# A change to a kernel

A Trainium2 kernel in raw Bass. Each change is traced through the code before it is run; then its result is given, and at the end why.

## The inputs

From the reference program:

~~~python
kernel_name = 'mk_adaln_d1_jaxref_r8_479349'
_drawn_inputs = setup_inputs
def setup_inputs(seed: int=0):
    np.random.seed(seed)
    _w = jnp.asarray
    def _L0_attn_setup():
        import jax, jax.numpy as jnp
        import numpy as np
        B, S, H = (4, 256, 256)
        key = jax.random.key(seed)
        k1, k2, k3 = jax.random.split(key, 3)
        xav_qkv = float(np.sqrt(6.0 / (H + 3 * H)))
        xav_out = float(np.sqrt(6.0 / (H + H)))
        return {'hidden_states': jax.random.normal(k1, (B, S, H), dtype=jnp.float32), 'w_qkv': jax.random.uniform(k2, (3 * H, H), minval=-xav_qkv, maxval=xav_qkv, dtype=jnp.float32), 'b_qkv': jnp.zeros((3 * H,), dtype=jnp.float32), 'w_out': jax.random.uniform(k3, (H, H), minval=-xav_out, maxval=xav_out, dtype=jnp.float32), 'b_out': jnp.zeros((H,), dtype=jnp.float32)}
    _L0_attn_in = _L0_attn_setup()
    def _L0_ffn_setup():
        import jax, jax.numpy as jnp
        import numpy as np
        GROUP_SIZE = 64
        def ternary_quant(w_fp32, g=GROUP_SIZE):
            w = w_fp32.astype(jnp.bfloat16)
            w_g = w.reshape(-1, g)
            scale = jnp.clip(jnp.mean(jnp.abs(w_g), axis=-1, keepdims=True), 1e-08, None)
            q = jnp.clip(jnp.round(w_g / scale), -1, 1)
            w_hat = (q * scale).reshape(w.shape)
            return w + jax.lax.stop_gradient(w_hat - w)
        def rms_norm(x):
            eps = jnp.finfo(x.dtype).eps.astype(jnp.float32)
            xf = x.astype(jnp.float32)
            inv = jax.lax.rsqrt(jnp.mean(xf * xf, axis=-1, keepdims=True) + eps)
            return (xf * inv).astype(x.dtype)
        key = jax.random.key(seed)
        k1, k2, k3 = jax.random.split(key, 3)
        B, S, D = (2, 256, 256)
        H = 4 * D
        x = jax.random.normal(k1, (B, S, D), dtype=jnp.float32).astype(jnp.bfloat16)
        w_gate_up = jax.random.normal(k2, (2 * H, D), dtype=jnp.float32) * 0.02
        w_proj = jax.random.normal(k3, (D, H), dtype=jnp.float32) * 0.02
        return {'x': x, 'w_gate_up': w_gate_up, 'w_proj': w_proj}
    _L0_ffn_in = _L0_ffn_setup()
    _L0_c = _w((lambda *s: np.random.randn(*s).astype(np.float32) * 0.05)(2, 256))
    _L0_wmod = _w((lambda *s: np.random.randn(*s).astype(np.float32) * 0.05)(256, 6 * 256) * 256 ** (-0.5))
    _d = {'L0_attn_hidden_states': _L0_attn_in['hidden_states'], 'L0_attn_w_qkv': _L0_attn_in['w_qkv'], 'L0_attn_b_qkv': _L0_attn_in['b_qkv'], 'L0_attn_w_out': _L0_attn_in['w_out'], 'L0_attn_b_out': _L0_attn_in['b_out'], 'L0_ffn_w_gate_up': _L0_ffn_in['w_gate_up'], 'L0_ffn_w_proj': _L0_ffn_in['w_proj'], 'L0_c': _L0_c, 'L0_wmod': _L0_wmod}
    _x0 = _d['L0_attn_hidden_states']
    _d['L0_attn_hidden_states'] = jax.random.normal(jax.random.fold_in(jax.random.key(seed), 1), (2, 512, 256), dtype=_x0.dtype)
    del _x0
    return _d
def setup_inputs(seed=0):
    import zlib
    import numpy as np
    out = dict(_drawn_inputs(seed))
    spreads = {'L0_attn_b_qkv': (0.0, 0.333), 'L0_attn_b_out': (0.0, 0.338)}
    factors = {}
    for name, (base, spread) in spreads.items():
        noise = np.random.default_rng([zlib.crc32(name.encode()), seed]).standard_normal(out[name].shape)
        drawn = base * np.exp(spread * noise) if base else spread * noise
        out[name] = jnp.asarray(drawn.astype(out[name].dtype))
    for name, factor in factors.items():
        out[name] = (out[name] * factor).astype(out[name].dtype)
    return out
~~~

## The kernel

This version passes the check below. Parts that the changes do not touch are left out, as marked.

~~~python
import concourse.bass as bass
from concourse import mybir
from contextlib import ExitStack
F32 = mybir.dt.float32
F32R = mybir.dt.float32r
BF16 = mybir.dt.bfloat16
FP16 = mybir.dt.float16
ALU = mybir.AluOpType
ACT = mybir.ActivationFunctionType
AX = mybir.AxisListType
P = 128
B, S, D = 2, 512, 256
HID = 4 * D
TB = S // P
NT = B * TB
DC = D // P
HT = HID // P
GROUP = 64
CH = 1024
NG = CH // GROUP
GU_CHUNKS = 2 * HID * D // (P * CH)
PR_CHUNKS = D * HID // (P * CH)
NCH = GU_CHUNKS + PR_CHUNKS
CT = HT // PR_CHUNKS
STAGE = 4
WARM = [7, 3]
SCALE = 1.0 / 16.0
LN_EPS = 1e-5
RMS_EPS = 2.0 ** -23
MIN_SCALE = 1.0011717677116394e-08
MAGIC = 1.5 * 2.0 ** 23
SPLIT = 1.0 + 2.0 ** -9
SA, CA, GA, SB, CB, GB = range(6)
RATIO_STEPS = 6
# ... lines 35 to 61 stand in the diff
        _ORDER += [("z2T", 1, 0, 4), ("z2T", 1, 1, 5)]
    if _u in W_T_AFTER_HIDDEN:
# ... lines 64 to 66 left out
for _n in range(NT):
# ... lines 68 to 77 left out
def build(nc, x_d, wqkv_d, bqkv_d, wout_d, bout_d, wgu_d, wpr_d, c_d, wmod_d, out_d):
    ctx = ExitStack()
    with ctx:
        attention = ExitStack()
        def sb(name, shape, dt=F32, scope=ctx):
            return scope.enter_context(nc.sbuf_tensor(name, shape, dt))
        def sem(name):
            return ctx.enter_context(nc.semaphore(name))
# ... lines 86 to 96 left out
        modc = sb("modc", [P, 6, DC, B])
        gabs = sb("gabs", [P, DC, B])
        gsgn = sb("gsgn", [P, DC, B])
        cbo = sb("cbo", [P, DC])
# ... lines 101 to 103 left out
        gaB = sb("gaB_sb", [P, B, D])
        gcbB = sb("gcbB_sb", [P, B, D])
# ... lines 106 to 111 stand in the diff
        mv = sb("mv", [P, NT, 2])
        stats2 = sb("stats2", [P, NT, 6])
        mv2 = sb("mv2", [P, NT, 2])
# ... lines 115 to 119 left out
        rowmax = sb("rowmax", [P, NT])
        smax = sb("smax", [P, NT])
        nbias = sb("nbias", [P, NT])
        rsum = sb("rsum", [P, NT])
        rinv = sb("rinv", [P, NT])
# ... lines 125 to 127 left out
        wq = sb("wq", [P, NCH, CH], BF16)
        gsum = sb("gsum", [P, NCH, NG])
        gscale = sb("gscale", [P, NCH, NG], BF16)
        ginv = sb("ginv", [P, NCH, NG])
        quant = sb("quant", [P, 2, CH], FP16)
# ... lines 133 to 152 stand in the diff
        sg = sb("sg", [P, 2, S])
        g32 = sb("g32", [P, 2, S])
# ... lines 155 to 160 left out
        d_x = [sem(f"d_x{k}") for k in range(2 * B)]
        d_wqk, d_wv, d_wout = sem("d_wqk"), sem("d_wv"), sem("d_wout")
        d_modA, d_modG, d_modB = sem("d_modA"), sem("d_modG"), sem("d_modB")
        d_w = [sem(f"d_w{k}") for k in range(NCH)]
# ... lines 165 to 167 left out
        s_dve = sem("s_dve")
# ... lines 169 to 176 left out
        s_cbo = sem("s_cbo")
        s_res = sem("s_res")
# ... lines 179 to 203 stand in the diff
        s_tern = sem("s_tern")
        s_wT = sem("s_wT")
# ... lines 206 to 214 left out
        def written(eng, *use):
            k, n = USES[use]
            eng.wait_ge(bank_written[k], n + 1)
            return bank[k]
        def reader_done(name, *at):
            if name in ("S", "PT", "PV", "V", "gate", "up", "Y", "ms"):
# ... lines 221 to 227 stand in the diff
                    "woT": (s_woT, 1), "vecs": (s_vecs, 1), "M": (s_M, 1), "cbo": (s_cbo, 1),
                    "gaB": (s_B, 1), "gcbB": (s_B, 2), "gbB": (s_B, 3)}[name]
# ... lines 230 to 233 left out
        def _(sp):
# ... lines 235 to 238 left out
            def load_x(b):
                for half in range(2):
                    i = TB // 2 * half
                    sp.dma_start(x[:, b * TB + i:b * TB + i + 2, :].rearrange("p i d -> p (i d)"),
                                 x_v[b, :, i * D:(i + 2) * D]).then_inc(d_x[2 * b + half], 16)
# ... lines 244 to 250 left out
            sp.dma_start(wmod[:, :, 2 * D:3 * D], wmod_v[:, :, 2 * D:3 * D]).then_inc(d_modG, 16)
# ... lines 252 to 270 left out
        def _(pool):
# ... lines 272 to 280 left out
            def link(ins):
                chain[0] += 1
                ins.then_inc(s_pool, 1)
                pool.wait_ge(s_pool, chain[0])
# ... lines 285 to 290 left out
            def add_bias(n):
                pool.wait_ge(s_B, 2)
                pool.wait_ge(s_z, n + 1)
                pool.tensor_tensor(x[:, n, :], x[:, n, :], gcbB[:, n // TB, :], ALU.add).then_inc(s_xb, 1)
            def rstd2_of(n):
                pool.wait_ge(s_mv2, n + 1)
# ... lines 297 to 303 left out
            def straight_through(k, step):
                w, t = wq[:, QORDER[k], :], what[:, k % 2, :]
                if step == 0:
                    pool.wait_ge(s_what, k + 1)
                    pool.tensor_tensor(t, t, w, ALU.subtract).then_inc(s_tern, 1)
# ... lines 309 to 332 stand in the diff
                ins = pool.tensor_tensor(acc[:, b, :], acc[:, b, :], sq[:, u % 2, :], ALU.add)
                ins.then_inc(s_acc, 1)
# ... lines 335 to 337 left out
            rms_of(1)
        @block.scalar
# ... lines 340 to 358 stand in the diff
                ins.then_inc(s_B, 1)
            def exponentials(n):
                ps = written(act, "S", n)
                act.wait_ge(s_nb, n + 1)
                if n >= 2:
                    written(act, "PT", n - 2)
                ins = act.activation(prob[:, n % 2, :], ps[:, :], ACT.Exp, bias=nbias[:, n:n + 1],
                                     scale=SCALE, accum_out=rsum[:, n:n + 1])
                ins.then_inc(s_prob, 1)
            def prob_t(n):
# ... lines 369 to 390 stand in the diff
                    dst = wguT[:, c, :, :, :].rearrange("p d t h -> p (d t h)")
                    ins = act.activation(dst, ps, ACT.Copy)
                else:
                    oc = c - GU_CHUNKS
                    ins = act.activation(wprT[:, :, oc * P:(oc + 1) * P],
# ... lines 396 to 435 stand in the diff
                    act.wait_ge(s_g, u - 1)
                ins = act.activation(sg[:, u % 2, :], ps[:, :], ACT.Silu)
                ins.then_inc(s_sg, 1)
            def halves(u):
                c, b, t = HIDDEN[u]
                act.wait_ge(s_g, u + 1)
                act.activation(ghi[:, b, c * CT + t, :], g32[:, u % 2, :], ACT.Copy).then_inc(s_ghi, 1)
                if c * CT + t == 0:
                    dst = acc[:, b, :]
                else:
                    dst = sq[:, u % 2, :]
                    if u >= 3:
                        act.wait_ge(s_acc, added(u - 2))
                act.activation(dst, g32[:, u % 2, :], ACT.Square).then_inc(s_sq, 1)
            silu(0)
            for u in range(1, len(HIDDEN) + 1):
                if u - 2 in W_T_AFTER_HIDDEN:
                    w_t(QORDER[len(W_T_AFTER) + W_T_AFTER_HIDDEN.index(u - 2)])
# ... lines 454 to 469 stand in the diff
                    if i % 2 == 0:
# ... lines 471 to 476 left out
            def normalise(b):
                dve.wait_ge(s_rstd, b + 1)
                for n in range(b * TB, b * TB + TB):
                    dve.tensor_scalar(z[:, n, :], x[:, n, :], mv[:, n, 0:1], rstd[:, n:n + 1],
                                      ALU.subtract, ALU.mult).then_inc(s_z, 1)
# ... lines 482 to 494 left out
            def values(n):
                ps = written(dve, "V", n)
# ... lines 497 to 557 stand in the diff
                                      ps[:, 0:(last - first) * DC * B])
                ins.then_inc(s_mod, 1)
                dve.wait_ge(s_mod, part + 1)
                if ready is not None:
# ... lines 562 to 572 stand in the diff
            dve.wait_ge(s_ec, 1)
            link(dve.tensor_scalar(e1[:, :, :], ec[:, :, :], 1.0, None, ALU.add))
            link(dve.reciprocal(rc[:, :, :], e1[:, :, :]))
# ... lines 576 to 599 stand in the diff
            for oc in range(DC):
# ... lines 601 to 635 stand in the diff
                dve.wait_ge(s_sg, u + 1)
# ... lines 637 to 642 left out
            def rest(u):
                c, b, t = HIDDEN[u]
                dve.wait_ge(s_ghi, u + 1)
                dve.tensor_tensor(glo[:, b, c * CT + t, :], g32[:, u % 2, :],
                                  ghi[:, b, c * CT + t, :].bitcast(F32), ALU.subtract).then_inc(s_glo, 1)
            def mean_squares(b):
                ps = written(dve, "ms", b)
                dve.tensor_scalar(msq[:, b * TB:b * TB + TB], ps[:, 0:TB], 1.0 / HID, RMS_EPS,
                                  ALU.mult, ALU.add).then_inc(s_msq, 1)
            product(0)
            for u in range(1, len(HIDDEN) + 1):
# ... lines 654 to 661 stand in the diff
                b = n // TB
                ps = written(dve, "Y", n)
                if n % TB == 0:
                    dve.wait_ge(s_rms, b + 1)
                dve.scalar_tensor_tensor(y[:, n % 2, :], ps[:, 0:D], rms[:, n:n + 1], gbB[:, b, :],
                                         ALU.mult, ALU.mult).then_inc(s_y, 1)
# ... lines 668 to 670 left out
                dve.tensor_tensor(x[:, n, :], x[:, n, :], y[:, n % 2, :], ALU.add).then_inc(s_out, 1)
        @block.tensor
        def _(pe):
            def take(*use):
                k, n = USES[use]
                if n:
                    pe.wait_ge(*reader_done(*BEFORE[use]))
                return bank[k]
            def done(ins, *use):
                ins.then_inc(bank_written[USES[use][0]], 1)
            def z_t(name, b, dc, ready):
                ps = take(name, b, dc)
                for i in range(TB):
                    pe.wait_ge(ready, b * TB + i + 1)
# ... lines 685 to 687 left out
            def modulation(name, first, last):
                ps = take(name)
                for s in range((last - first) * DC):
                    col = first * D + s * P
                    for k in range(2):
# ... lines 693 to 712 stand in the diff
                ins = pe.matmul(ps[:, :], ones[:, :], src[:, :, :].rearrange("p s q -> p (s q)"),
                                start=True, stop=True)
                done(ins, name)
# ... lines 716 to 726 stand in the diff
                for k in range(TB):
                    ins = pe.transpose(ps[:, k * P:(k + 1) * P], prob[:, n % 2, k * P:(k + 1) * P], ident[:, :])
                done(ins, "PT", n)
# ... lines 730 to 741 stand in the diff
                for j in range(CH // P):
                    if c < GU_CHUNKS:
                        dc, t = j // CT, j % CT
                        src = wq[:, c, t * D + dc * P:t * D + (dc + 1) * P]
                    else:
                        half, t = j // CT, j % CT
                        src = wq[:, c, half * P * CT + t:(half + 1) * P * CT:CT]
                    ins = pe.transpose(ps[:, j * P:(j + 1) * P], src, identb[:, :])
                done(ins, "wT", c)
# ... lines 751 to 790 left out
                                       ident[:, :])
# ... lines 792 to 811 stand in the diff
                    ins = pe.matmul(ps[:, oc:oc + 1], woT[:, j, oc * P:(oc + 1) * P], cols[:, 0, j, 4:5],
# ... lines 813 to 815 left out
            pe.wait_ge(s_M, 1)
            pe.wait_ge(s_vecs, 1)
# ... lines 818 to 828 left out
            for n in range(TB, NT):
# ... lines 830 to 851 stand in the diff
            last_of = [max(u for u, h in enumerate(HIDDEN) if h[1] == b) for b in range(B)]
            def squares(b):
# ... lines 854 to 859 left out
            for u, (c, b, t) in enumerate(HIDDEN):
                if t == 0:
# ... lines 862 to 868 stand in the diff
                    z_t("z2T", 1, 0, s_z2)
# ... lines 870 to 874 left out
            pe.wait_ge(s_wT, NCH)
# ... lines 876 to 890 left out
def kernel(**inputs):
# ... lines 892 to 897 left out
    for name in _INS:
        a = _np.ascontiguousarray(inputs[name])
        arrays[f"in_{name}"] = a
        args.append(nc.dram_tensor(f"in_{name}", a.shape, _mybir.dt.from_np(a.dtype), kind="ExternalInput").ap())
# ... lines 902 to 905 left out
~~~

## The check

Each version is built for the chip and then run in the instruction-level simulator with its race detector on. The run must end, and the outputs must be finite and agree with the reference within bounds. A version can fail by a data race, a semaphore race, a deadlock, NaN or inf, wrong values, a read of memory that it has not written, or a refusal by the build. The simulator fills memory that was never written with NaN and refuses most reads of bytes that still belong to an earlier tile.

## Change 1, to the kernel above

~~~diff
--- before.py
+++ after.py
@@ -35,27 +35,33 @@
 QORDER = [0, 2, 1, 3, 4, 5]
 BLOCKS = [(0, 0), (1, 0), (0, 1), (1, 1)]
 HIDDEN = [(c, b, t) for c, b in BLOCKS for t in range(CT)]
-W_T_AFTER = [2, 3, 4, 6]
+W_T_AFTER = [2, 3, 4, 7]
+GB_AT = 1
+Z2T_AFTER = 6
+QUANT_AT = {0: [(3, 0), (3, 1)], 1: [(3, 2), (3, 3)], 2: [(3, 4), (3, 5), (3, 6)], 3: [(4, 0)],
+            4: [(4, 1), (4, 2)], 5: [(4, 3)], 6: [(4, 4), (4, 5)], 7: [(4, 6)], 8: []}
 W_T_AFTER_HIDDEN = [4, 13]
 MS0_AFTER = 9
 _ORDER = [
     ("cols", 6), ("A", 0), ("vecs", 1), ("modA", 6), ("woT", 7), ("zT", 0, 0, 4), ("zT", 0, 1, 5),
-    ("modG", 6), ("T", 0, 0, 2), ("T", 0, 1, 3), ("M", 0), ("cbo", 6), ("gaB", 4), ("V", 0, 6), ("V", 1, 7),
+    ("M", 0), ("modG", 6), ("T", 0, 0, 2), ("T", 0, 1, 3), ("cbo", 6), ("gaB", 4), ("V", 0, 6), ("V", 1, 7),
     ("S", 0, 0), ("S", 1, 1), ("V", 2, 6), ("V", 3, 7), ("zT", 1, 0, 4), ("zT", 1, 1, 5),
     ("T", 1, 0, 2), ("T", 1, 1, 3), ("gcbB", 4), ("V", 4, 6), ("V", 5, 7), ("V", 6, 6), ("V", 7, 7),
     ("modB", 5),
 ]
-for _n in range(NT):
-    _ORDER.append(("PT", _n, 2 + _n % 2))
-    if _n + 2 < NT:
-        _ORDER.append(("S", _n + 2, _n % 2))
-    _ORDER.append(("PV", _n, 6 + _n % 2))
-    if _n == 1:
+for _m in range(NT + 1):
+    if _m < NT:
+        _ORDER.append(("PT", _m, 2 + _m % 2))
+    if _m + 2 < NT:
+        _ORDER.append(("S", _m + 2, _m % 2))
+    if _m >= 1:
+        _ORDER.append(("PV", _m - 1, 7 - _m % 2))
+    if _m == GB_AT:
         _ORDER.append(("gbB", 5))
-    if _n == 5:
+    if _m in W_T_AFTER:
+        _ORDER.append(("wT", QORDER[W_T_AFTER.index(_m)], 4 + _m % 2))
+    if _m == Z2T_AFTER:
         _ORDER += [("z2T", 0, 0, 4), ("z2T", 0, 1, 5)]
-    if _n in W_T_AFTER:
-        _ORDER.append(("wT", QORDER[W_T_AFTER.index(_n)], 4 + _n % 2))
 for _u in range(len(HIDDEN)):
     _ORDER += [("gate", _u, _u % 2), ("up", _u, 2 + _u % 2)]
     if _u == 2:
@@ -106,6 +112,9 @@
         gbB = sb("gbB_sb", [P, B, D])
         uk = sb("uk", [P, DC])
         bqr = sb("bqr", [P, 2, P])
+        h32 = sb("h32", [P, DC, S])
+        hhi = sb("hhi", [P, DC, B, S], F32R)
+        hlo = sb("hlo", [P, DC, B, S], F32R)
         bqbk = sb("bqbk", [P, 1])
         cqs = sb("cqs", [P, NT])
         stats = sb("stats", [P, NT, 6])
@@ -133,20 +142,21 @@
         what = sb("what", [P, 2, CH], BF16)
         wguT = sb("wguT", [P, GU_CHUNKS, DC, CT, P], F32R)
         wprT = sb("wprT", [P, HT, D], F32R)
-        h2 = sb("h2", [P, DC, S])
-        h2hi = sb("h2hi", [P, DC, B, S], F32R)
-        h2lo = sb("h2lo", [P, DC, B, S], F32R)
         wqkv = sb("wqkv", [P, 3, 2, D], scope=attention)
         wout = sb("wout", [P, DC, D], scope=attention)
         wmod = sb("wmod", [P, 2, 6 * D], scope=attention)
         woT = sb("woT_sb", [P, 2, D], scope=attention)
-        A = sb("A_sb", [P, DC, D], scope=attention)
-        M = sb("M_sb", [P, DC, D + 2], scope=attention)
-        hT = sb("hT", [P, DC, B, S], scope=attention)
-        TT = sb("TT", [P, DC, B, S], scope=attention)
-        V = sb("V_sb", [P, NT, D], scope=attention)
+        Ahi = sb("Ahi", [P, DC, D], F32R, attention)
+        Alo = sb("Alo", [P, DC, D], F32R, attention)
+        Mhi = sb("Mhi", [P, DC, D + 2], F32R, attention)
+        Mlo = sb("Mlo", [P, DC, D + 2], F32R, attention)
+        Thi = sb("Thi", [P, DC, B, S], F32R, attention)
+        Tlo = sb("Tlo", [P, DC, B, S], F32R, attention)
+        Vhi = sb("Vhi", [P, NT, D], F32R, attention)
+        Vlo = sb("Vlo", [P, NT, D], F32R, attention)
         prob = sb("prob", [P, 2, S], scope=attention)
-        probT = sb("probT", [P, 2, TB, P], scope=attention)
+        PThi = sb("PThi", [P, 2, TB * P], F32R, attention)
+        PTlo = sb("PTlo", [P, 2, TB * P], F32R, attention)
         attention.close()
         ghi = sb("ghi", [P, B, HT, S], F32R)
         glo = sb("glo", [P, B, HT, S], F32R)
@@ -179,25 +189,31 @@
         s_y = sem("s_y")
         s_modA = sem("s_modA")
         s_modB = sem("s_modB")
+        s_Ahi = sem("s_Ahi")
         s_A = sem("s_A")
         s_woT = sem("s_woT")
+        s_Mhi = sem("s_Mhi")
         s_M = sem("s_M")
+        s_mcol = sem("s_mcol")
         s_vecs = sem("s_vecs")
         s_diag = sem("s_diag")
         s_B = sem("s_B")
-        s_hT = sem("s_hT")
+        s_h = sem("s_h")
+        s_hi = sem("s_hi")
+        s_lo = sem("s_lo")
+        s_Thi = sem("s_Thi")
         s_T = sem("s_T")
         s_V = sem("s_V")
+        s_Vhi = sem("s_Vhi")
+        s_Vlo = sem("s_Vlo")
         s_xb = sem("s_xb")
         s_nb = sem("s_nb")
         s_prob = sem("s_prob")
+        s_PThi = sem("s_PThi")
         s_probT = sem("s_probT")
         s_mv2 = sem("s_mv2")
         s_rstd2 = sem("s_rstd2")
         s_z2 = sem("s_z2")
-        s_h2 = sem("s_h2")
-        s_hi = sem("s_hi")
-        s_lo = sem("s_lo")
         s_cast = sem("s_cast")
         s_ratio = sem("s_ratio")
         s_what = sem("s_what")
@@ -221,7 +237,7 @@
                 return {"S": s_prob, "PT": s_probT, "PV": s_res, "V": s_V, "gate": s_sg, "up": s_g,
                         "Y": s_y, "ms": s_msq}[name], at[0] + 1
             if name in ("zT", "T", "z2T"):
-                return {"zT": s_hT, "T": s_T, "z2T": s_h2}[name], DC * at[0] + at[1] + 1
+                return s_T if name == "T" else s_h, DC * (at[0] + (B if name == "z2T" else 0)) + at[1] + 1
             if name == "wT":
                 return s_wT, QORDER.index(at[0]) + 1
             return {"cols": (s_cols, 1), "modA": (s_mod, 1), "modG": (s_mod, 2), "modB": (s_mod, 3), "A": (s_A, 1),
@@ -309,24 +325,34 @@
                 else:
                     pool.wait_ge(s_tern, 2 * k + 1)
                     pool.tensor_tensor(w, w, t, ALU.add).then_inc(s_tern, 1)
+            def values_lo(n):
+                pool.wait_ge(s_V, n + 1)
+                pool.wait_ge(s_Vhi, n + 1)
+                pool.tensor_tensor(Vlo[:, n, :], z[:, n, :], Vhi[:, n, :].bitcast(F32),
+                                   ALU.subtract).then_inc(s_Vlo, 1)
             rstd_of(0)
             rstd_of(1)
-            add_bias(0)
+            for n in range(TB):
+                values_lo(n)
             straight_through(0, 0)
             straight_through(0, 1)
+            add_bias(0)
             add_bias(1)
+            for n in range(TB, NT):
+                values_lo(n)
             straight_through(1, 0)
             straight_through(1, 1)
             for n in range(NT):
                 if n + 2 < NT:
                     add_bias(n + 2)
                 rstd2_of(n)
-                if n in (0, 2, 4):
-                    straight_through(2 + n // 2, 0)
-                    straight_through(2 + n // 2, 1)
+                if n in (0, 2, 5):
+                    k = {0: 2, 2: 3, 5: 4}[n]
+                    straight_through(k, 0)
+                    straight_through(k, 1)
             for u, (c, b, t) in enumerate(HIDDEN):
-                if u in (5, 9):
-                    straight_through(5, u // 9)
+                if u in (8, 11):
+                    straight_through(5, u // 11)
                 if c * CT + t == 0:
                     continue
                 pool.wait_ge(s_sq, u + 1)
@@ -340,19 +366,25 @@
         def _(act):
             act.wait_ge(s_cols, 1)
             act.activation(ec[:, :, :], cols[:, 0, :, 0:2], ACT.Exp, scale=-1.0).then_inc(s_ec, 1)
-            def h_chunk(b, dc):
-                ps = written(act, "zT", b, dc)
+            def input_chunk(name, b, dc, shift):
+                use = DC * (b + (B if name == "z2T" else 0)) + dc
+                ps = written(act, name, b, dc)
                 if b == 0 and dc == 0:
-                    act.wait_ge(s_modA, 1)
-                ins = act.activation(hT[:, dc, b, :], ps[:, :], ACT.Identity, bias=modc[:, SA, dc, b:b + 1],
-                                     scale=modc[:, CA, dc, b:b + 1])
-                ins.then_inc(s_hT, 1)
-            def t_chunk(b, dc):
+                    act.wait_ge(s_modA if name == "zT" else s_modB, 1)
+                if use >= DC:
+                    act.wait_ge(s_lo, use - DC + 1)
+                act.activation(h32[:, dc, :], ps[:, :], ACT.Identity, bias=modc[:, shift, dc, b:b + 1],
+                               scale=modc[:, shift + 1, dc, b:b + 1]).then_inc(s_h, 1)
+                act.wait_ge(s_h, use + 1)
+                act.activation(hhi[:, dc, b, :], h32[:, dc, :], ACT.Copy).then_inc(s_hi, 1)
+            def t_hi(b, dc):
                 ps = written(act, "T", b, dc)
                 if b == 0 and dc == 0:
                     act.wait_ge(s_vecs, 1)
-                ins = act.activation(TT[:, dc, b, :], ps[:, :], ACT.Identity, bias=uk[:, dc:dc + 1])
-                ins.then_inc(s_T, 1)
+                act.activation(Thi[:, dc, b, :], ps[:, :], ACT.Identity, bias=uk[:, dc:dc + 1]).then_inc(s_Thi, 1)
+            def v_hi(n):
+                act.wait_ge(s_V, n + 1)
+                act.activation(Vhi[:, n, :], z[:, n, :], ACT.Copy).then_inc(s_Vhi, 1)
             def spread(name, dst):
                 ps = written(act, name)
                 ins = act.activation(dst[:, :, :].rearrange("p b d -> p (b d)"), ps[:, :], ACT.Copy)
@@ -369,22 +401,11 @@
                 ps = written(act, "PT", n)
                 if n >= 2:
                     written(act, "PV", n - 2)
-                ins = act.activation(probT[:, n % 2, :, :].rearrange("p k q -> p (k q)"), ps[:, :], ACT.Copy)
-                ins.then_inc(s_probT, 1)
+                    act.wait_ge(s_probT, n - 1)
+                act.activation(PThi[:, n % 2, :], ps[:, :], ACT.Copy).then_inc(s_PThi, 1)
             def cast(k):
                 act.wait_ge(d_w[k], 16)
                 act.activation(wq[:, QORDER[k], :], raw[:, k % STAGE, :], ACT.Copy).then_inc(s_cast, 1)
-            def h2_chunk(b, dc):
-                ps = written(act, "z2T", b, dc)
-                if b == 0 and dc == 0:
-                    act.wait_ge(s_modB, 1)
-                if b == 1:
-                    act.wait_ge(s_lo, dc + 1)
-                ins = act.activation(h2[:, dc, :], ps[:, :], ACT.Identity, bias=modc[:, SB, dc, b:b + 1],
-                                     scale=modc[:, CB, dc, b:b + 1])
-                ins.then_inc(s_h2, 1)
-                act.wait_ge(s_h2, DC * b + dc + 1)
-                act.activation(h2hi[:, dc, b, :], h2[:, dc, :], ACT.Copy).then_inc(s_hi, 1)
             def w_t(c):
                 ps = written(act, "wT", c)[:, :].bitcast(BF16)
                 if c < GU_CHUNKS:
@@ -396,40 +417,47 @@
                                          ps.rearrange("p (h o) -> p h o", h=HT), ACT.Copy)
                 ins.then_inc(s_wT, 1)
             ps = written(act, "A")
-            act.activation(A[:, :, :].rearrange("p c e -> p (c e)"), ps[:, :], ACT.Copy).then_inc(s_A, 1)
+            act.activation(Ahi[:, :, :].rearrange("p c e -> p (c e)"), ps[:, :], ACT.Copy).then_inc(s_Ahi, 1)
             ps = written(act, "woT")
             act.activation(woT[:, :, :].rearrange("p j o -> p (j o)"), ps[:, :], ACT.Copy).then_inc(s_woT, 1)
-            h_chunk(0, 0)
-            h_chunk(0, 1)
+            input_chunk("zT", 0, 0, SA)
+            input_chunk("zT", 0, 1, SA)
             cast(0)
+            ps = written(act, "M")
+            act.activation(Mhi[:, :, 0:D], ps[:, :].rearrange("p (c o) -> p c o", c=DC), ACT.Copy).then_inc(s_Mhi, 1)
+            t_hi(0, 0)
             cast(1)
-            t_chunk(0, 0)
-            t_chunk(0, 1)
-            ps = written(act, "M")
-            act.activation(M[:, :, 0:D], ps[:, :].rearrange("p (c o) -> p c o", c=DC), ACT.Copy).then_inc(s_M, 1)
+            t_hi(0, 1)
             spread("gaB", gaB)
-            h_chunk(1, 0)
-            h_chunk(1, 1)
+            v_hi(0)
+            v_hi(1)
+            cast(2)
             exponentials(0)
-            t_chunk(1, 0)
-            t_chunk(1, 1)
+            v_hi(2)
+            v_hi(3)
+            input_chunk("zT", 1, 0, SA)
+            input_chunk("zT", 1, 1, SA)
+            exponentials(1)
+            t_hi(1, 0)
+            t_hi(1, 1)
             spread("gcbB", gcbB)
-            exponentials(1)
-            cast(2)
+            for n in range(TB, NT):
+                v_hi(n)
             cast(3)
-            for n in range(NT):
-                prob_t(n)
-                if n + 2 < NT:
-                    exponentials(n + 2)
-                if n + 4 < NCH:
-                    cast(n + 4)
-                if n == 2:
+            for m in range(NT + 1):
+                if m < NT:
+                    prob_t(m)
+                if m + 2 < NT:
+                    exponentials(m + 2)
+                if m + 4 < NCH:
+                    cast(m + 4)
+                if m - 1 == GB_AT:
                     spread("gbB", gbB)
-                if n - 1 in W_T_AFTER:
-                    w_t(QORDER[W_T_AFTER.index(n - 1)])
-                if n == 6:
-                    h2_chunk(0, 0)
-                    h2_chunk(0, 1)
+                if m - 1 in W_T_AFTER:
+                    w_t(QORDER[W_T_AFTER.index(m - 1)])
+                if m - 1 == Z2T_AFTER:
+                    input_chunk("z2T", 0, 0, SB)
+                    input_chunk("z2T", 0, 1, SB)
             def silu(u):
                 ps = written(act, "gate", u)
                 if u >= 2:
@@ -454,16 +482,18 @@
                 if u < len(HIDDEN):
                     silu(u)
                 if u == 3:
-                    h2_chunk(1, 0)
-                    h2_chunk(1, 1)
+                    input_chunk("z2T", 1, 0, SB)
+                    input_chunk("z2T", 1, 1, SB)
                 halves(u - 1)
         @block.vector
         def _(dve):
             chain = [0]
-            def link(ins):
+            def mark(ins):
                 chain[0] += 1
                 ins.then_inc(s_dve, 1)
-                dve.wait_ge(s_dve, chain[0])
+                return chain[0]
+            def link(ins):
+                dve.wait_ge(s_dve, mark(ins))
             def stats_of(b):
                 for i in range(TB):
                     n = b * TB + i
@@ -497,61 +527,80 @@
                 if n == 0:
                     dve.wait_ge(s_B, 1)
                 dve.tensor_scalar(cqs[:, n:n + 1], ps[:, D:D + 1], bqbk[:, 0:1], SCALE, ALU.add, ALU.mult)
-                ins = dve.tensor_tensor(V[:, n, :], ps[:, 0:D], gaB[:, n // TB, :], ALU.mult)
-                ins.then_inc(s_V, 1)
-            def maximum(n):
+                dve.tensor_tensor(z[:, n, :], ps[:, 0:D], gaB[:, n // TB, :], ALU.mult).then_inc(s_V, 1)
+            def row_maximum(n):
                 ps = written(dve, "S", n)
-                link(dve.reduce_max(rowmax[:, n:n + 1], ps[:, :], AX.X))
-                link(dve.tensor_scalar(smax[:, n:n + 1], rowmax[:, n:n + 1], SCALE, cqs[:, n:n + 1],
-                                       ALU.mult, ALU.add))
+                return mark(dve.reduce_max(rowmax[:, n:n + 1], ps[:, :], AX.X))
+            def maximum(n, ready):
+                dve.wait_ge(s_dve, ready)
+                return mark(dve.tensor_scalar(smax[:, n:n + 1], rowmax[:, n:n + 1], SCALE, cqs[:, n:n + 1],
+                                              ALU.mult, ALU.add))
+            def bias(n, ready):
+                dve.wait_ge(s_dve, ready)
                 dve.tensor_scalar(nbias[:, n:n + 1], smax[:, n:n + 1], -1.0, cqs[:, n:n + 1],
                                   ALU.mult, ALU.add).then_inc(s_nb, 1)
-            def residual(n):
+            def prob_lo(n):
+                ps = written(dve, "PT", n)
+                dve.wait_ge(s_PThi, n + 1)
+                if n >= 2:
+                    written(dve, "PV", n - 2)
+                dve.tensor_tensor(PTlo[:, n % 2, :], ps[:, :], PThi[:, n % 2, :].bitcast(F32),
+                                  ALU.subtract).then_inc(s_probT, 1)
+            def t_lo(b, dc):
+                ps = written(dve, "T", b, dc)
+                dve.wait_ge(s_Thi, DC * b + dc + 1)
+                dve.scalar_tensor_tensor(Tlo[:, dc, b, :], ps[:, :], uk[:, dc:dc + 1],
+                                         Thi[:, dc, b, :].bitcast(F32), ALU.add, ALU.subtract).then_inc(s_T, 1)
+            def input_lo(use, dc):
+                dve.wait_ge(s_hi, DC * use + dc + 1)
+                dve.tensor_tensor(hlo[:, dc, use % B, :], h32[:, dc, :], hhi[:, dc, use % B, :].bitcast(F32),
+                                  ALU.subtract).then_inc(s_lo, 1)
+            def inverse_sum(n):
                 dve.wait_ge(s_prob, n + 1)
-                link(dve.reciprocal(rinv[:, n:n + 1], rsum[:, n:n + 1]))
+                return mark(dve.reciprocal(rinv[:, n:n + 1], rsum[:, n:n + 1]))
+            def residual(n, ready):
+                dve.wait_ge(s_dve, ready)
                 ps = written(dve, "PV", n)
                 dve.wait_ge(s_xb, n + 1)
-                ins = dve.scalar_tensor_tensor(x[:, n, :], ps[:, 0:D], rinv[:, n:n + 1], x[:, n, :],
-                                               ALU.mult, ALU.add)
-                ins.then_inc(s_res, 1)
-                dve.wait_ge(s_res, n + 1)
-                link(dve.bn_stats(stats2[:, n, :], x[:, n, :]))
-                dve.bn_aggr(mv2[:, n, :], stats2[:, n, :]).then_inc(s_mv2, 1)
+                dve.scalar_tensor_tensor(x[:, n, :], ps[:, 0:D], rinv[:, n:n + 1], x[:, n, :],
+                                         ALU.mult, ALU.add).then_inc(s_res, 1)
             def normalise2(n):
                 dve.wait_ge(s_rstd2, n + 1)
+                dve.wait_ge(s_Vlo, n + 1)
                 dve.tensor_scalar(z[:, n, :], x[:, n, :], mv2[:, n, 0:1], rstd2[:, n:n + 1],
                                   ALU.subtract, ALU.mult).then_inc(s_z2, 1)
             def each_of(v, c):
                 return v[:, c, :].unsqueeze(2).to_broadcast([P, NG, GROUP])
             def groups(v):
                 return v.rearrange("p (g n) -> p g n", n=GROUP)
-            def means(k):
-                c, done_steps = QORDER[k], RATIO_STEPS * k
-                dve.wait_ge(s_cast, k + 1)
-                dve.tensor_reduce(gsum[:, c, :], groups(wq[:, c, :]), AX.X, ALU.add,
-                                  apply_absolute_value=True).then_inc(s_ratio, 1)
-                dve.wait_ge(s_ratio, done_steps + 1)
-                dve.tensor_scalar(gscale[:, c, :], gsum[:, c, :], 1.0 / GROUP, MIN_SCALE, ALU.mult, ALU.max)\
-                   .then_inc(s_ratio, 1)
-                dve.wait_ge(s_ratio, done_steps + 2)
-                dve.reciprocal(ginv[:, c, :], gscale[:, c, :]).then_inc(s_ratio, 1)
-            def rounded(k):
-                c, q, done_steps = QORDER[k], quant[:, k % 2, :], RATIO_STEPS * k
-                dve.wait_ge(s_ratio, done_steps + 3)
-                if k >= 2:
+            def quantise(k, step):
+                c, q = QORDER[k], quant[:, k % 2, :]
+                if step == 0:
+                    dve.wait_ge(s_cast, k + 1)
+                else:
+                    dve.wait_ge(s_ratio, RATIO_STEPS * k + step)
+                if step == 3 and k >= 2:
                     dve.wait_ge(s_what, k - 1)
-                dve.scalar_tensor_tensor(groups(q), groups(wq[:, c, :]), 1.0 / SPLIT, each_of(ginv, c),
-                                         ALU.mult, ALU.mult).then_inc(s_ratio, 1)
-                dve.wait_ge(s_ratio, done_steps + 4)
-                dve.tensor_scalar(q, q, MAGIC, MAGIC, ALU.add, ALU.subtract).then_inc(s_ratio, 1)
-                dve.wait_ge(s_ratio, done_steps + 5)
-                dve.tensor_scalar(q, q, 1.0, -1.0, ALU.min, ALU.max).then_inc(s_ratio, 1)
-            def scaled(k):
-                dve.wait_ge(s_ratio, RATIO_STEPS * (k + 1))
-                if k >= 2:
-                    dve.wait_ge(s_tern, 2 * (k - 1))
-                dve.tensor_tensor(groups(what[:, k % 2, :]), groups(quant[:, k % 2, :]),
-                                  each_of(gscale, QORDER[k]), ALU.mult).then_inc(s_what, 1)
+                if step == 0:
+                    ins = dve.tensor_reduce(gsum[:, c, :], groups(wq[:, c, :]), AX.X, ALU.add,
+                                            apply_absolute_value=True)
+                elif step == 1:
+                    ins = dve.tensor_scalar(gscale[:, c, :], gsum[:, c, :], 1.0 / GROUP, MIN_SCALE,
+                                            ALU.mult, ALU.max)
+                elif step == 2:
+                    ins = dve.reciprocal(ginv[:, c, :], gscale[:, c, :])
+                elif step == 3:
+                    ins = dve.scalar_tensor_tensor(groups(q), groups(wq[:, c, :]), 1.0 / SPLIT,
+                                                   each_of(ginv, c), ALU.mult, ALU.mult)
+                elif step == 4:
+                    ins = dve.tensor_scalar(q, q, MAGIC, MAGIC, ALU.add, ALU.subtract)
+                elif step == 5:
+                    ins = dve.tensor_scalar(q, q, 1.0, -1.0, ALU.min, ALU.max)
+                else:
+                    if k >= 2:
+                        dve.wait_ge(s_tern, 2 * (k - 1))
+                    ins = dve.tensor_tensor(groups(what[:, k % 2, :]), groups(q), each_of(gscale, c), ALU.mult)
+                ins.then_inc(s_ratio if step < RATIO_STEPS else s_what, 1)
             def modulation(part, first, last, ready=None):
                 ps = written(dve, ("modA", "modG", "modB")[part])
                 ins = dve.tensor_copy(modc[:, first:last, :, :].rearrange("p j c b -> p (j c b)"),
@@ -562,11 +611,6 @@
                     slot = first + 1
                     dve.tensor_scalar(modc[:, slot, :, :], modc[:, slot, :, :], 1.0, None, ALU.add)\
                        .then_inc(ready, 1)
-            def lower(b):
-                for dc in range(DC):
-                    dve.wait_ge(s_hi, DC * b + dc + 1)
-                    dve.tensor_tensor(h2lo[:, dc, b, :], h2[:, dc, :], h2hi[:, dc, b, :].bitcast(F32),
-                                      ALU.subtract).then_inc(s_lo, 1)
             ps = written(dve, "cols")
             ins = dve.tensor_copy(cols[:, :, :, :].rearrange("p a k r -> p (a k r)"), ps[:, 0:24])
             ins.then_inc(s_cols, 1)
@@ -576,24 +620,46 @@
             dve.tensor_tensor(sc[:, :, :], cols[:, 0, :, 0:2], rc[:, :, :], ALU.mult).then_inc(s_sc, 1)
             dve.tensor_copy(bqr[:, :, :], cols[:, 0, :, 2:3].to_broadcast([P, 2, P])).then_inc(s_bqr, 1)
             stats_of(0)
+            ps = written(dve, "A")
+            dve.wait_ge(s_Ahi, 1)
+            dve.tensor_tensor(Alo[:, :, :].rearrange("p c e -> p (c e)"), ps[:, :],
+                              Ahi[:, :, :].rearrange("p c e -> p (c e)").bitcast(F32),
+                              ALU.subtract).then_inc(s_A, 1)
             ps = written(dve, "vecs")
+            wqbk = ps[:, 2:4].unsqueeze(2).to_broadcast([P, DC, 2])
+            dve.tensor_copy(Mhi[:, :, D:D + 2], wqbk).then_inc(s_mcol, 1)
             dve.tensor_copy(uk[:, :], ps[:, 0:2])
-            dve.tensor_copy(M[:, :, D:D + 1].rearrange("p c o -> p (c o)"), ps[:, 2:4])
-            dve.tensor_copy(bqbk[:, :], ps[:, 4:5]).then_inc(s_vecs, 1)
+            dve.tensor_copy(bqbk[:, :], ps[:, 4:5])
+            dve.wait_ge(s_mcol, 1)
+            dve.tensor_tensor(Mlo[:, :, D:D + 2], wqbk, Mhi[:, :, D:D + 2].bitcast(F32),
+                              ALU.subtract).then_inc(s_vecs, 1)
             modulation(0, SA, CA + 1, s_modA)
             normalise(0)
+            input_lo(0, 0)
             stats_of(1)
+            input_lo(0, 1)
+            ps = written(dve, "M")
+            dve.wait_ge(s_Mhi, 1)
+            dve.tensor_tensor(Mlo[:, :, 0:D], ps[:, :].rearrange("p (c o) -> p c o", c=DC),
+                              Mhi[:, :, 0:D].bitcast(F32), ALU.subtract).then_inc(s_M, 1)
             modulation(1, GA, GA + 1)
             gate(GA)
             diagonals(diag, modc[:, GA, :, :])
-            normalise(1)
-            means(0)
+            t_lo(0, 0)
+            quantise(0, 0)
+            t_lo(0, 1)
             ps = written(dve, "cbo")
             dve.tensor_tensor(cbo[:, :], ps[:, 0:DC], cols[:, 1, :, 5], ALU.add).then_inc(s_cbo, 1)
+            normalise(1)
             values(0)
             values(1)
-            maximum(0)
-            maximum(1)
+            quantise(0, 1)
+            for n in range(2):
+                top = row_maximum(n)
+                quantise(0, 2 + 2 * n)
+                top = maximum(n, top)
+                quantise(0, 3 + 2 * n)
+                bias(n, top)
             values(2)
             values(3)
             dve.wait_ge(s_cbo, 1)
@@ -601,35 +667,56 @@
                 last = dve.tensor_scalar(gcb[:, oc, :], modc[:, GA, oc, :], cbo[:, oc:oc + 1], None, ALU.mult)
             link(last)
             diagonals(diag2, gcb[:, :, :])
-            rounded(0)
-            scaled(0)
-            means(1)
-            values(4)
-            values(5)
-            rounded(1)
-            scaled(1)
-            values(6)
-            values(7)
+            quantise(0, 6)
+            input_lo(1, 0)
+            input_lo(1, 1)
+            for step in range(4):
+                quantise(1, step)
+            t_lo(1, 0)
+            quantise(1, 4)
+            t_lo(1, 1)
+            quantise(1, 5)
+            quantise(1, 6)
+            for n in range(TB, NT):
+                values(n)
+            quantise(2, 0)
             modulation(2, SB, GB + 1, s_modB)
             gate(GB)
             dve.wait_ge(s_B, 1)
             diagonals(diag, modc[:, GB, :, :])
-            means(2)
-            rounded(2)
-            for n in range(NT):
-                if n + 2 < NT:
-                    maximum(n + 2)
-                if n in (0, 2, 4, 7):
-                    scaled({0: 2, 2: 3, 4: 4, 7: 5}[n])
-                residual(n)
-                if n >= 1:
-                    normalise2(n - 1)
-                if n in (0, 2, 5):
-                    means({0: 3, 2: 4, 5: 5}[n])
-                if n in (1, 3, 6):
-                    rounded({1: 3, 3: 4, 6: 5}[n])
-                if n == 6:
-                    lower(0)
+            for step in range(1, RATIO_STEPS + 1):
+                quantise(2, step)
+            for m in range(NT + 1):
+                pieces = QUANT_AT[m]
+                if m < NT:
+                    prob_lo(m)
+                if m + 2 < NT:
+                    top = row_maximum(m + 2)
+                if m >= 1:
+                    inverse = inverse_sum(m - 1)
+                if m + 2 < NT:
+                    top = maximum(m + 2, top)
+                if m >= 2:
+                    normalise2(m - 2)
+                if m + 2 < NT:
+                    bias(m + 2, top)
+                if m - 1 == Z2T_AFTER:
+                    input_lo(2, 0)
+                    input_lo(2, 1)
+                if m >= 1:
+                    residual(m - 1, inverse)
+                for k, step in pieces[0:1]:
+                    quantise(k, step)
+                if m >= 1:
+                    dve.wait_ge(s_res, m)
+                    squares = mark(dve.bn_stats(stats2[:, m - 1, :], x[:, m - 1, :]))
+                for k, step in pieces[1:2]:
+                    quantise(k, step)
+                if m >= 1:
+                    dve.wait_ge(s_dve, squares)
+                    dve.bn_aggr(mv2[:, m - 1, :], stats2[:, m - 1, :]).then_inc(s_mv2, 1)
+                for k, step in pieces[2:]:
+                    quantise(k, step)
             normalise2(NT - 1)
             def product(u):
                 ps = written(dve, "up", u)
@@ -654,8 +741,11 @@
                 if u < len(HIDDEN):
                     product(u)
                 if u == 4:
-                    lower(1)
+                    input_lo(3, 0)
+                    input_lo(3, 1)
                 rest(u - 1)
+                if 1 <= u <= RATIO_STEPS + 1:
+                    quantise(5, u - 1)
                 if u == MS0_AFTER + 1:
                     mean_squares(0)
             for n in range(NT):
@@ -693,20 +783,28 @@
                         ins = pe.matmul(ps[:, s * B:s * B + B], wmod[:, k, col:col + P], sc[:, k, :],
                                         start=(k == 0), stop=(k == 1))
                 done(ins, name)
+            def split_product(out, halves, steps, upper=None, lower=None):
+                if upper:
+                    pe.wait_ge(*upper)
+                for h, g in ((0, 0), (0, 1), (1, 0)):
+                    if h + g == 1 and h == 0 and lower:
+                        pe.wait_ge(*lower)
+                    for k in range(steps):
+                        a, b = halves(k)
+                        ins = pe.matmul(out, a[h], b[g], start=(k == h == g == 0), stop=(h == 1 and k == steps - 1))
+                return ins
             def q_keys(b, ec_):
                 ps = take("T", b, ec_)
-                for dc in range(DC):
-                    pe.wait_ge(s_hT, DC * b + dc + 1)
-                    ins = pe.matmul(ps[:, :], A[:, dc, ec_ * P:(ec_ + 1) * P], hT[:, dc, b, :],
-                                    start=(dc == 0), stop=(dc == DC - 1))
-                done(ins, "T", b, ec_)
+                done(split_product(
+                    ps[:, :], lambda dc: ([a[:, dc, ec_ * P:(ec_ + 1) * P] for a in (Ahi, Alo)],
+                                          [h[:, dc, b, :] for h in (hhi, hlo)]),
+                    DC, (s_hi, DC * (b + 1)), (s_lo, DC * (b + 1))), "T", b, ec_)
             def values(n):
                 b, i = n // TB, n % TB
                 ps = take("V", n)
-                for dc in range(DC):
-                    ins = pe.matmul(ps[:, 0:D + 1], hT[:, dc, b, i * P:(i + 1) * P], M[:, dc, 0:D + 1],
-                                    start=(dc == 0), stop=(dc == DC - 1))
-                done(ins, "V", n)
+                done(split_product(
+                    ps[:, 0:D + 2], lambda dc: ([h[:, dc, b, i * P:(i + 1) * P] for h in (hhi, hlo)],
+                                                [m[:, dc, :] for m in (Mhi, Mlo)]), DC), "V", n)
             def spread(name, src, k):
                 ps = take(name)
                 pe.wait_ge(s_diag, k)
@@ -716,11 +814,10 @@
             def scores(n):
                 b, i = n // TB, n % TB
                 ps = take("S", n)
-                pe.wait_ge(s_T, DC * (b + 1))
-                for dc in range(DC):
-                    ins = pe.matmul(ps[:, :], TT[:, dc, b, i * P:(i + 1) * P], hT[:, dc, b, :],
-                                    start=(dc == 0), stop=(dc == DC - 1))
-                done(ins, "S", n)
+                done(split_product(
+                    ps[:, :], lambda dc: ([t[:, dc, b, i * P:(i + 1) * P] for t in (Thi, Tlo)],
+                                          [h[:, dc, b, :] for h in (hhi, hlo)]),
+                    DC, (s_Thi, DC * (b + 1)), (s_T, DC * (b + 1))), "S", n)
             def prob_t(n):
                 ps = take("PT", n)
                 pe.wait_ge(s_prob, n + 1)
@@ -730,12 +827,12 @@
             def context(n):
                 b = n // TB
                 ps = take("PV", n)
-                pe.wait_ge(s_probT, n + 1)
-                pe.wait_ge(s_V, TB * (b + 1))
-                for k in range(TB):
-                    ins = pe.matmul(ps[:, 0:D], probT[:, n % 2, k, :], V[:, b * TB + k, :],
-                                    start=(k == 0), stop=(k == TB - 1))
-                done(ins, "PV", n)
+                pe.wait_ge(s_Vhi, TB * (b + 1))
+                pe.wait_ge(s_Vlo, TB * (b + 1))
+                done(split_product(
+                    ps[:, 0:D], lambda k: ([p[:, n % 2, k * P:(k + 1) * P] for p in (PThi, PTlo)],
+                                           [v[:, b * TB + k, :] for v in (Vhi, Vlo)]),
+                    TB, (s_PThi, n + 1), (s_probT, n + 1)), "PV", n)
             def w_t(c):
                 ps = take("wT", c)[:, :].bitcast(BF16)
                 pe.wait_ge(s_tern, 2 * (QORDER.index(c) + 1))
@@ -792,20 +889,19 @@
             done(ins, "woT")
             z_t("zT", 0, 0, s_z)
             z_t("zT", 0, 1, s_z)
-            pe.wait_ge(d_modG, 16)
-            modulation("modG", GA, GA + 1)
-            pe.wait_ge(s_A, 1)
-            pe.wait_ge(s_hT, DC)
-            q_keys(0, 0)
-            q_keys(0, 1)
+            ps = take("M")
             pe.wait_ge(s_woT, 1)
-            ps = take("M")
             pe.wait_ge(d_wv, 16)
             for dc in range(DC):
                 for j in range(2):
                     ins = pe.matmul(ps[:, dc * D:(dc + 1) * D], wqkv[:, 2, j, dc * P:(dc + 1) * P],
                                     woT[:, j, :], start=(j == 0), stop=(j == 1))
             done(ins, "M")
+            pe.wait_ge(d_modG, 16)
+            modulation("modG", GA, GA + 1)
+            pe.wait_ge(s_A, 1)
+            q_keys(0, 0)
+            q_keys(0, 1)
             ps = take("cbo")
             for oc in range(DC):
                 for j in range(2):
@@ -830,22 +926,24 @@
                 values(n)
             pe.wait_ge(d_modB, 16)
             modulation("modB", SB, GB + 1)
-            for n in range(NT):
-                prob_t(n)
-                if n + 2 < NT:
-                    scores(n + 2)
-                context(n)
-                if n == 1:
+            for m in range(NT + 1):
+                if m < NT:
+                    prob_t(m)
+                if m + 2 < NT:
+                    scores(m + 2)
+                if m >= 1:
+                    context(m - 1)
+                if m == GB_AT:
                     spread("gbB", diag, 3)
-                if n == 5:
+                if m in W_T_AFTER:
+                    w_t(QORDER[W_T_AFTER.index(m)])
+                if m == Z2T_AFTER:
                     z_t("z2T", 0, 0, s_z2)
                     z_t("z2T", 0, 1, s_z2)
-                if n in W_T_AFTER:
-                    w_t(QORDER[W_T_AFTER.index(n)])
             def hidden(name, u, c, b, t):
                 ps = take(name, u)
                 for dc in range(DC):
-                    for h, half in enumerate((h2hi, h2lo)):
+                    for h, half in enumerate((hhi, hlo)):
                         ins = pe.matmul(ps[:, :], wguT[:, c, dc, t, :], half[:, dc, b, :],
                                         start=(dc == 0 and h == 0), stop=(dc == DC - 1 and h == 1))
                 done(ins, name, u)
@@ -862,7 +960,7 @@
                     if b == 0:
                         pe.wait_ge(s_wT, 2 * c + 2)
                     if c == 0:
-                        pe.wait_ge(s_lo, DC * (b + 1))
+                        pe.wait_ge(s_lo, DC * (B + b + 1))
                 hidden("gate", u, c, b, t)
                 hidden("up", u, c + PR_CHUNKS, b, t)
                 if u == 2:
~~~

### Trace

1. The hunks, in order.
- Tables: `M` moves ahead of `modG`; PV is delayed one trip; `W_T_AFTER` becomes [2,3,4,7]; `QUANT_AT` is new.
- Tiles: `h32/hhi/hlo` are shared by both phases. A, M, T, V and probT become F32R hi/lo pairs in the attention scope.
- Semaphores: hi/lo counters are added and `s_h` covers zT and z2T. `reader_done` follows.
- Pool: `values_lo`, and moved `straight_through` calls.
- ACT: `input_chunk`, `t_hi`, `v_hi`, `PThi`, new order.
- DVE: lo parts, `quantise` in steps, an M pass, loop of NT+1 trips.
- PE: `split_product`, M before modG, delayed context.

2. Space. Does the larger attention scope overrun, or overlay something live? It now holds 6144+2048+12288+2048, then 4096 (A), 4128 (M), 16384 (T), 16384 (V), 4096 (prob), 8192 (PT): 75808 bytes, against 59408 before. The overlay holds `ghi`+`glo` 65536, `sg`+`g32` 8192, then the omitted tiles, among them the live `acc` and `sq` (4096 each by their use), which makes at least 81920. The peak therefore does not grow; `h32/hhi/hlo` only replace `h2/h2hi/h2lo`.
The new overlap includes `sg`, `g32` and possibly `sq` over `prob/PThi/PTlo`. `sg` is first written in `silu(0)` after `written(act, "gate", 0)`. That matmul follows `context(7)` on PE, and the Trainium skill's TensorE page states that matmuls complete in program order. `g32` waits `s_sg`, and `acc` and `sq` wait `s_g`. Pool's reads of `Vhi` end before `s_Vlo`, which `context` awaits. No early access overlaps.

3. Banks. Does `_ORDER` still match PE's issue order? At the front, M takes bank 0 after A, and `take` waits `s_A`, which DVE raises after the last read of A. modG takes bank 6 after modA.
In the loop, PV(m-1) is on 7-m%2: m=1 gives bank 6 for n=0, m=8 gives bank 7 for n=7. PE issues prob_t, scores, context, gbB, wT, z2T, the table's order. wT goes to banks 4,5,4 at m=2,3,4; z2T to 4,5 at m=6; wT to 5 at m=7 after `s_h` 6. The lines for V, S and the second zT are partly left out, but their table order is untouched.

4. Do ACT and DVE now read one bank at once, which the Trainium skill's PSUM page calls a collision? A: DVE waits `s_Ahi`. M: `s_Mhi`. T: `s_Thi`. PT: `s_PThi`. S: ACT's Exp waits `s_nb`, after DVE's maximum. V and vecs are read by DVE alone. Each bank's release (`s_A`, `s_M`, `s_T`, `s_probT`) is raised by the later reader.

5. `h32` has one slot per dc. Uses run 0..7; from use 2 on, `act.wait_ge(s_lo, use - DC + 1)` orders the overwrite. Use 4 waits `s_lo` 3, from `input_lo(1,0)`. `hhi[:, dc, 0]` is rewritten after z2T at m=6, behind every batch 0 matmul on PE; batch 1 is rewritten after hidden u=2. Hidden waits `s_lo` DC*(B+b+1) = 6, then 8, matching.

6. `z` now also carries V. Can DVE's `values(n)` overwrite what PE still transposes? V(n) needs `hhi` from those transposes and comes later on PE, so `written(dve, "V", n)` closes it. ACT reads z in `v_hi`, Pool in `values_lo` after `s_Vhi`; `normalise2` waits `s_Vlo` n+1, covering both readers.

7. Initialisation. `Mhi[:, :, 0:D]` is ACT's, columns D..D+1 DVE's, and both halves of `Mlo` are written. PE waits `s_M` and `s_vecs` before `values`, at the printed waits after cbo. The 258-column product fits a 512-word bank. `uk` and `bqbk` precede the `s_vecs` increment on the in-order DVE queue, and later DVE readers go through `s_Thi` or V, which depend on `s_vecs`. `cqs` is written before V's product; `maximum` waits on a later DVE completion.

8. `split_product`: start holds only for k=h=g=0, stop for h=1 at the last k. The three terms omit lo·lo, which is negligible. `Tlo` is (ps+uk)-Thi, the right remainder. Each DVE operation has at most one PSUM tensor input, and Pool's reads only SBUF. An F32R output on Pool is new; the Trainium skill does not say anything against or for it, while DVE already writes `glo` that way.

9. Deadlock at the front. DVE: Alo, vecs, modA, normalise(0), `input_lo(0,0)` (ACT needs zT and `s_modA`, both available), `stats_of(1)`, `input_lo(0,1)`, M. ACT reaches `Mhi` after both input chunks and `cast(0)`; PE's M needs only `s_A`, `s_woT` and weights. PE then does modG and T with `s_hi`, `s_lo` at 2. DVE `t_lo`, cbo, normalise(1); Pool has done `rstd_of(1)` first. `values(0)` waits `s_B` 1, which ACT raises after `t_hi(0,1)`. ACT's `exponentials(0)` needs S0, PE's next after V1, and bias(0). Then values(2..3) precede the second input chunks, `input_lo(1,·)` and T. No circle.

10. Quantiser. `s_ratio` grows strictly by chunk: steps 0..5 of each k end before k+1 starts. `quantise(2,6)` waits `s_tern` 2, done by Pool before `add_bias(0)`. (3,6) at m=2 waits 4, from `straight_through(1)`, ahead of Pool's loop. (4,6) at m=7 waits 6, from Pool trip n=0. (5,6) at hidden u=7 waits 8, from n=2. Pool's n=5 waits `s_what` 5, given at m=7; DVE meanwhile needs `s_rstd2` 6 and `s_xb` 7, both raised earlier. At m=8, `normalise2(6)` needs `s_rstd2` 7, after (4,6). Pool's u=8 needs `s_what` 6 from DVE u=7, and wT at u=13 needs `s_tern` 12 from u=11.

11. Loop trips. m=0: PT0, PThi, PTlo, S2, bias(2), Exp(2). m=2: `prob_t(2)` on ACT waits PV0 and `s_probT` 1; both exist from m=1, so PThi's reuse is safe. m=7: DVE's `input_lo(2,·)` waits ACT's z2T chunks, which need PE at m=6 and `normalise2(3)` at m=5; PThi(7) precedes them. Last trip: context(7), residual(7) with `s_xb` 8 from n=5. wT at m=4 on bank 4 waits ACT's `w_t` at m=3, which is free to run. All end.

12. Weighing. The riskiest new access is `z` as V's store, closed by `dve.wait_ge(s_Vlo, n + 1)`; next is the wider overlay, closed by PE order before gate(0). Residual doubt lies in the omitted PE lines and Pool's F32R output. The forecast is a pass.

Verdict before the run: it passes the check (chance of passing: 83 in 100).

### Result

The version passed the check.

## Why change 1 passed

A near version deadlocked:

~~~text
DeadlockException: Deadlock detected!
simulate(): machine quiescent with 33 timeline(s) still parked — deadlock:
  core 0 I-109: parked on SemWait { wait: SyncWait { sync_type: semaphore, id: 156, ant_name: Some("s_V"), wait_mode: sem_ge_imm, wait_value: Some(3), wait_reg: None }, receive_overhead_ns: 8 }
  core 0 I-1283: parked on SemWait { wait: SyncWait { sync_type: semaphore, id: 152, ant_name: Some("s_hi"), wait_mode: sem_ge_imm, wait_value: Some(4), wait_reg: None }, receive_overhead_ns: 29 }
  core 0 I-290: parked on SemWait { wait: SyncWait { sync_type: semaphore, id: 160, ant_name: Some("s_nb"), wait_mode: sem_ge_imm, wait_value: Some(1), wait_reg: None }, receive_overhead_ns: 8 }
[cut]
~~~

From that version to this one:

~~~diff
--- before.py
+++ after.py
@@ -657,7 +657,7 @@
             for n in range(2):
                 top = row_maximum(n)
-                quantise(0, 2 + n)
+                quantise(0, 2 + 2 * n)
                 top = maximum(n, top)
-                quantise(0, 4 + n)
+                quantise(0, 3 + 2 * n)
                 bias(n, top)
             values(2)
~~~

The easiest place to break is the chunk 0 quantiser split over the score loop. `quantise` with step 1 to 6 first does `dve.wait_ge(s_ratio, RATIO_STEPS * k + step)`, and each step below 6 adds one, so for k=0 the steps must be issued in order. Steps 0 and 1 come earlier and make 2. `quantise(0, 2 + 2 * n)` and `quantise(0, 3 + 2 * n)` then give 2, 3 in trip 0 and 4, 5 in trip 1; `s_ratio` reaches 6 for `quantise(0, 6)`.

The near version's `2 + n` and `4 + n` give 2, 4, then 3, 5. After step 2 the count is 3, and step 4 waits for 4. Step 3, the only next increment, stands behind it on the same DVE queue.

So `bias(0)` is never issued: the wait `s_nb` 1 fits `exponentials(0)`. `values(2)` is never issued: `s_V` 3 fits Pool's `values_lo(2)`. ACT, stuck there, never reaches the second batch's input chunks: `s_hi` 4 fits PE's `q_keys(1, 0)`. The message does not name the instructions, and its printed part shows no `s_ratio` wait, so these matches are likely. The rule comes from the code.

On a chip. No chip run of this version is shown, and a pass in the simulator leaves that open.

The trace in hindsight. Recounted: the scope totals 75808 and 59408, banks 6 and 7 for the first and last PV, `s_lo` 6 then 8, and `s_tern` 2, 4, 6, 8, 12 all agree with the code. Step 10 is the one that bears on the near version: "steps 0..5 of each k end before k+1 starts" is true, but the order inside chunk 0 was not run by hand. The trips give 2, 3, 4, 5. Step 9 passed over the same loop on its way to `bias(0)`. Steps 2 and 3 rest partly on left-out lines: the omitted tiles after `glo`, and the PE calls for S, V and the second zT. The pass settles Pool's F32R output and those lines for the checker only.

To carry over. When a chain of steps, each waiting for the running count of one semaphore, is spread through a loop on one in-order engine, write out the step numbers trip by trip and check that each wait value is already reached by steps issued earlier.
